# Start of the adaLN kernel: split modulation weights, batch 0's modulation rows computed directly on all partitions, and the remaining modulation and state-matrix set-up moved behind the first normalisation

A Trainium2 kernel in Tile, reviewed for correctness before it was run.

## The reference

~~~python
import numpy as np
import jax
import jax.numpy as jnp
def _softmax(x, axis=-1):
    return jax.nn.softmax(x, axis=axis)
def _gelu(x):
    return jax.nn.gelu(x, approximate=True)
def _silu(x):
    return jax.nn.silu(x)
def _sigmoid(x):
    return jax.nn.sigmoid(x)
def _layernorm(x, axis=-1, eps=1e-05):
    m = jnp.mean(x, axis=axis, keepdims=True)
    v = jnp.var(x, axis=axis, keepdims=True)
    return (x - m) / jnp.sqrt(v + eps)
def _scatter_add(tgt, idx, src, axis=0):
    return tgt.at[idx].add(src)
def _segment_sum(src, seg, n):
    return jax.ops.segment_sum(src, seg, n)
kernel_name = 'mk_adaln_d1_jaxref_r4_ea2fef'
def setup_inputs(seed: int=0):
    np.random.seed(seed)
    _w = jnp.asarray
    def _L0_attn_setup():
        import jax, jax.numpy as jnp
        import numpy as np
        D_MODEL, D_STATE, D_CONV, EXPAND = (256, 16, 4, 2)
        D_INNER = EXPAND * D_MODEL
        B, L = (2, 1024)
        LN_EPS = 1e-05
        def _layernorm(x, gamma, beta):
            mu = jnp.mean(x, axis=-1, keepdims=True)
            var = jnp.mean(jnp.square(x - mu), axis=-1, keepdims=True)
            return (x - mu) * jax.lax.rsqrt(var + LN_EPS) * gamma + beta
        def _causal_depthwise_conv(xp, conv_w, conv_b):
            lhs = jnp.pad(xp.transpose(0, 2, 1), ((0, 0), (0, 0), (D_CONV - 1, 0)))
            out = jax.lax.conv_general_dilated(lhs, conv_w, window_strides=(1,), padding='VALID', dimension_numbers=('NCH', 'OIH', 'NCH'), feature_group_count=D_INNER)
            return out.transpose(0, 2, 1) + conv_b
        key = jax.random.key(seed)
        ks = jax.random.split(key, 6)
        x = jax.random.normal(ks[0], (B, L, D_MODEL), dtype=jnp.float32)
        ln_gamma = jnp.ones((D_MODEL,), jnp.float32)
        ln_beta = jnp.zeros((D_MODEL,), jnp.float32)
        W_in = jax.random.normal(ks[1], (2 * D_INNER, D_MODEL), jnp.float32) / np.sqrt(D_MODEL).astype(np.float32)
        conv_w = jax.random.normal(ks[2], (D_INNER, 1, D_CONV), jnp.float32) * 0.1
        conv_b = jnp.zeros((D_INNER,), jnp.float32)
        W_out = jax.random.normal(ks[3], (D_MODEL, D_INNER), jnp.float32) / np.sqrt(D_INNER).astype(np.float32)
        A = jnp.eye(D_STATE, dtype=jnp.float32)
        Bm = jax.random.normal(ks[4], (D_STATE, D_INNER), jnp.float32) * 0.01
        Cm = jax.random.normal(ks[5], (D_STATE, D_INNER), jnp.float32) * 0.01
        return dict(x=x, ln_gamma=ln_gamma, ln_beta=ln_beta, W_in=W_in, conv_w=conv_w, conv_b=conv_b, W_out=W_out, A=A, Bm=Bm, Cm=Cm)
    _L0_attn_in = _L0_attn_setup()
    def _L0_ffn_setup():
        import jax, jax.numpy as jnp
        import numpy as np
        E, H, I = (8, 256, 1024)
        B, S = (4, 512)
        key = jax.random.key(seed)
        k0, k1, k2, k3 = jax.random.split(key, 4)
        s = 0.02
        return {'hidden_states': jax.random.normal(k0, (B, S, H), dtype=jnp.float32), 'w1': jax.random.normal(k1, (E, H, I), dtype=jnp.float32) * s, 'b1': jnp.zeros((E, I), dtype=jnp.float32), 'w2': jax.random.normal(k2, (E, I, H), dtype=jnp.float32) * s, 'b2': jnp.zeros((E, H), dtype=jnp.float32), 'wr': jax.random.normal(k3, (H, E), dtype=jnp.float32) * s, 'br': jnp.zeros((E,), dtype=jnp.float32)}
    _L0_ffn_in = _L0_ffn_setup()
    _L0_c = _w((lambda *s: np.random.randn(*s).astype(np.float32) * 0.05)(8, 256))
    _L0_wmod = _w((lambda *s: np.random.randn(*s).astype(np.float32) * 0.05)(256, 6 * 256) * 256 ** (-0.5))
    _d = {'L0_attn_x': _L0_attn_in['x'], 'L0_attn_ln_gamma': _L0_attn_in['ln_gamma'], 'L0_attn_ln_beta': _L0_attn_in['ln_beta'], 'L0_attn_W_in': _L0_attn_in['W_in'], 'L0_attn_conv_w': _L0_attn_in['conv_w'], 'L0_attn_conv_b': _L0_attn_in['conv_b'], 'L0_attn_W_out': _L0_attn_in['W_out'], 'L0_attn_A': _L0_attn_in['A'], 'L0_attn_Bm': _L0_attn_in['Bm'], 'L0_attn_Cm': _L0_attn_in['Cm'], 'L0_ffn_w1': _L0_ffn_in['w1'], 'L0_ffn_b1': _L0_ffn_in['b1'], 'L0_ffn_w2': _L0_ffn_in['w2'], 'L0_ffn_b2': _L0_ffn_in['b2'], 'L0_ffn_wr': _L0_ffn_in['wr'], 'L0_ffn_br': _L0_ffn_in['br'], 'L0_c': _L0_c, 'L0_wmod': _L0_wmod}
    _x0 = _d['L0_attn_x']
    _d['L0_attn_x'] = jax.random.normal(jax.random.fold_in(jax.random.key(seed), 1), (8, 512, 256), dtype=_x0.dtype)
    del _x0
    return _d
def reference(L0_attn_x, L0_attn_ln_gamma, L0_attn_ln_beta, L0_attn_W_in, L0_attn_conv_w, L0_attn_conv_b, L0_attn_W_out, L0_attn_A, L0_attn_Bm, L0_attn_Cm, L0_ffn_w1, L0_ffn_b1, L0_ffn_w2, L0_ffn_b2, L0_ffn_wr, L0_ffn_br, L0_c, L0_wmod):
    def _L0_attn_ref(x, ln_gamma, ln_beta, W_in, conv_w, conv_b, W_out, A, Bm, Cm):
        import jax, jax.numpy as jnp
        import numpy as np
        D_MODEL, D_STATE, D_CONV, EXPAND = (256, 16, 4, 2)
        D_INNER = EXPAND * D_MODEL
        B, L = (2, 1024)
        LN_EPS = 1e-05
        def _layernorm(x, gamma, beta):
            mu = jnp.mean(x, axis=-1, keepdims=True)
            var = jnp.mean(jnp.square(x - mu), axis=-1, keepdims=True)
            return (x - mu) * jax.lax.rsqrt(var + LN_EPS) * gamma + beta
        def _causal_depthwise_conv(xp, conv_w, conv_b):
            lhs = jnp.pad(xp.transpose(0, 2, 1), ((0, 0), (0, 0), (D_CONV - 1, 0)))
            out = jax.lax.conv_general_dilated(lhs, conv_w, window_strides=(1,), padding='VALID', dimension_numbers=('NCH', 'OIH', 'NCH'), feature_group_count=D_INNER)
            return out.transpose(0, 2, 1) + conv_b
        xn = _layernorm(x, ln_gamma, ln_beta)
        xz = jnp.einsum('bld,ed->ble', xn, W_in)
        x_part, z = jnp.split(xz, 2, axis=-1)
        x_conv = jax.nn.silu(_causal_depthwise_conv(x_part, conv_w, conv_b))
        u_seq = x_part.transpose(1, 0, 2)
        xc_seq = x_conv.transpose(1, 0, 2)
        z_seq = z.transpose(1, 0, 2)
        def step(state, inp):
            u_t, xc_t, z_t = inp
            state = state @ A.T + u_t @ Bm.T
            out = (xc_t + state @ Cm) * jax.nn.sigmoid(z_t)
            return (state, out)
        state0 = jnp.zeros((x.shape[0], D_STATE), x.dtype)
        _, ys = jax.lax.scan(step, state0, (u_seq, xc_seq, z_seq))
        y = ys.transpose(1, 0, 2)
        residual = jnp.einsum('bli,di->bld', y, W_out)
        return x + residual
    def _L0_ffn_ref(hidden_states, w1, b1, w2, b2, wr, br):
        import jax, jax.numpy as jnp
        import numpy as np
        E, H, I = (8, 256, 1024)
        B, S = (4, 512)
        b, s, h = hidden_states.shape
        x = hidden_states.reshape(-1, h)
        logits = x @ wr + br
        probs = jax.nn.softmax(logits, axis=-1)
        top_p, top_i = jax.lax.top_k(probs, 2)
        gate = top_p[:, 0] / (top_p[:, 0] + top_p[:, 1])
        top1 = top_i[:, 0]
        out = jnp.zeros_like(x)
        n_experts = w1.shape[0]
        for e in range(n_experts):
            hmid = jax.nn.gelu(x @ w1[e] + b1[e], approximate=False)
            hout = hmid @ w2[e] + b2[e]
            mask = top1 == e
            out = out + jnp.where(mask[:, None], hout * gate[:, None], 0.0)
        return out.reshape(b, s, h)
    x = L0_attn_x
    mod = (_silu(L0_c) @ L0_wmod).reshape(L0_c.shape[0], 6, 1, -1)
    sa, ca, ga, sb, cb, gb = (mod[:, 0], mod[:, 1], mod[:, 2], mod[:, 3], mod[:, 4], mod[:, 5])
    ga = (2 * (ga >= 0) - 1) * jnp.maximum(jnp.abs(ga), 0.25)
    gb = (2 * (gb >= 0) - 1) * jnp.maximum(jnp.abs(gb), 0.25)
    h = _layernorm(x, axis=-1) * (1 + ca) + sa
    x = x + ga * _L0_attn_ref(h, L0_attn_ln_gamma, L0_attn_ln_beta, L0_attn_W_in, L0_attn_conv_w, L0_attn_conv_b, L0_attn_W_out, L0_attn_A, L0_attn_Bm, L0_attn_Cm)
    h = _layernorm(x, axis=-1) * (1 + cb) + sb
    x = x + gb * _L0_ffn_ref(h, L0_ffn_w1, L0_ffn_b1, L0_ffn_w2, L0_ffn_b2, L0_ffn_wr, L0_ffn_br)
    return x
_drawn_inputs = setup_inputs
def setup_inputs(seed=0):
    import zlib
    import numpy as np
    out = dict(_drawn_inputs(seed))
    spreads = {'L0_attn_ln_gamma': (1.0, 0.6),
     'L0_attn_ln_beta': (0.0, 0.1),
     'L0_attn_conv_b': (0.0, 0.8),
     'L0_ffn_b1': (0.0, 0.8),
     'L0_ffn_b2': (0.0, 0.594),
     'L0_ffn_br': (0.0, 0.466)}
    factors = {'L0_attn_conv_w': 3.804, 'L0_ffn_w1': 3.851, 'L0_ffn_w2': 3.584, 'L0_ffn_wr': 3.064}
    for name, (base, spread) in spreads.items():
        noise = np.random.default_rng([zlib.crc32(name.encode()), seed]).standard_normal(out[name].shape)
        drawn = base * np.exp(spread * noise) if base else spread * noise
        out[name] = jnp.asarray(drawn.astype(out[name].dtype))
    for name, factor in factors.items():
        out[name] = (out[name] * factor).astype(out[name].dtype)
    return out
~~~

## The kernel before

This version passed the check below.

~~~python
from contextlib import ExitStack
import concourse.bass as bass
import concourse.tile as tile
from concourse import mybir
from concourse.masks import make_identity
from concourse.bass_types import dram_disjoint_views
from concourse._compat import with_exitstack
FP = mybir.dt.float32
I32 = mybir.dt.int32
AF = mybir.ActivationFunctionType
ALU = mybir.AluOpType
AX = mybir.AxisListType
PSUM = bass.MemoryType.PSUM
DRAM = bass.MemoryType.DRAM
P = 128
EPS = 1e-5
BLK = 256
OWN = 260
PAR = {}
_at = 0
for _name, _n in (
    ("b1", 64), ("bmT", 64), ("conv_w", 16), ("wr", 16), ("cT", 16),
    ("conv_b", 4), ("gamma", 2), ("beta", 2),
):
    PAR[_name] = (_at, _at + _n)
    _at += _n
NPAR = _at
@with_exitstack
def adaln_mamba_moe_kernel(
    ctx: ExitStack,
    tc: tile.TileContext,
    x: bass.AP,
    par: bass.AP,
    w_inT: bass.AP,
    w_outT: bass.AP,
    aa: bass.AP,
    cm: bass.AP,
    w1: bass.AP,
    w2: bass.AP,
    b2: bass.AP,
    br: bass.AP,
    wmod: bass.AP,
    out: bass.AP,
):
    nc = tc.nc
    B, L, D = x.shape
    DI = w_outT.shape[0]
    DS = cm.shape[0]
    E, _, FF = w1.shape
    TAPS = 4
    KD = D // P
    KI = DI // P
    KF = FF // P
    NT = L // P
    STEPS = L.bit_length() - 1
    TOK = B * L
    NB = TOK // P
    NBLK = TOK // BLK + E - 1
    JB = BLK // P
    assert 1 << STEPS == L and D == 2 * P
    cpool = ctx.enter_context(tc.tile_pool(name="const", bufs=1))
    dpool = ctx.enter_context(tc.tile_pool(name="scratch", bufs=1, space=DRAM))
    ident = cpool.tile([P, P], FP, name="ident")
    make_identity(nc, ident)
    nhalf = cpool.tile([P, NT], FP, name="nhalf")
    nc.gpsimd.memset(nhalf, -0.5)
    prio = cpool.tile([P, E], FP, name="prio")
    for e in range(E):
        nc.gpsimd.memset(prio[:, e : e + 1], float(E - e))
    pt = cpool.tile([P, NPAR], FP, name="pt")
    nc.sync.dma_start(out=pt, in_=par)
    def view(name, pattern=None, **kw):
        lo, hi = PAR[name]
        v = pt[:, lo:hi]
        return v.rearrange(pattern, **kw) if pattern else v
    bmT = view("bmT", "p (k s) -> p k s", s=DS)
    cw = view("conv_w", "p (k t) -> p k t", t=TAPS)
    cb_ = view("conv_b")
    wr = view("wr", "p (k e) -> p k e", e=E)
    cT = view("cT", "p (k b) -> p k b", b=B)
    gamma, beta = view("gamma"), view("beta")
    at = cpool.tile([DS, STEPS, 2, DS], FP, name="at")
    nc.sync.dma_start(out=at[:, 0], in_=aa)
    cmt = cpool.tile([DS, DI], FP, name="cmt")
    nc.sync.dma_start(out=cmt, in_=cm)
    brt = cpool.tile([P, E], FP, name="brt")
    nc.sync.dma_start(out=brt, in_=br.partition_broadcast(P))
    lower = cpool.tile([P, P], FP, name="lower")
    nc.gpsimd.memset(lower, 1.0)
    nc.gpsimd.affine_select(
        out=lower, in_=lower, pattern=[[1, P]], compare_op=ALU.is_gt, fill=0.0,
        base=0, channel_multiplier=-1,
    )
    ones = cpool.tile([P, P], FP, name="ones")
    nc.gpsimd.memset(ones, 1.0)
    tok = cpool.tile([P, NB], I32, name="tok")
    nc.gpsimd.iota(tok, pattern=[[P, NB]], base=0, channel_multiplier=1)
    run = cpool.tile([P, E], FP, name="run")
    for e in range(E):
        nc.gpsimd.memset(run[:, e : e + 1], float(e * TOK))
    iblk = cpool.tile([1, NBLK], I32, name="iblk")
    nc.gpsimd.iota(iblk, pattern=[[1, NBLK]], base=0, channel_multiplier=0)
    iblkf = cpool.tile([1, NBLK], FP, name="iblkf")
    nc.vector.tensor_copy(iblkf, iblk)
    NIDS = E * TOK + BLK
    ROW = OWN + 3 * D
    ids_d = dpool.tile([NIDS, 1], I32, name="ids_d")
    id_views = dram_disjoint_views(ids_d, NB)
    xp_d = dpool.tile([TOK + BLK, ROW], FP, name="xp_d")
    fill = cpool.tile([P, NIDS // P], I32, name="fill")
    nc.gpsimd.iota(fill, pattern=[[1, NIDS // P]], base=0, channel_multiplier=NIDS // P)
    nc.vector.tensor_single_scalar(fill, fill, BLK - 1, op=ALU.bitwise_and)
    nc.vector.tensor_single_scalar(fill, fill, TOK, op=ALU.add)
    zero = cpool.tile([P, ROW], FP, name="zero")
    nc.vector.memset(zero, 0.0)
    modT = cpool.tile([P, 4, B], FP, name="modT")
    mod_d = dpool.tile([B, 3 * D], FP, name="mod_d")
    modb_d = dpool.tile([B, 3 * D], FP, name="modb_d")
    CH, SP = 4, 32
    NC = L // CH
    CSTEPS = NC.bit_length() - 1
    with tc.tile_pool(name="wa", bufs=1) as wa, tc.tile_pool(
        name="a4", bufs=4
    ) as a4, tc.tile_pool(name="a3", bufs=3) as a3, tc.tile_pool(
        name="a2", bufs=2
    ) as a2, tc.tile_pool(name="a1", bufs=1) as a1, tc.tile_pool(
        name="sm", bufs=4
    ) as sm, tc.tile_pool(name="ps_t", bufs=2, space=PSUM) as ps_t, tc.tile_pool(
        name="ps_x", bufs=3, space=PSUM
    ) as ps_x, tc.tile_pool(name="ps_s", bufs=1, space=PSUM) as ps_s, tc.tile_pool(
        name="ps_o", bufs=2, space=PSUM
    ) as ps_o:
        def load_x(b):
            xt = a4.tile([P, NT, D], FP, name="xt")
            nc.sync.dma_start(out=xt, in_=x[b].rearrange("(n p) d -> p n d", p=P))
            return xt
        wm = wa.tile([P, KD, 6 * D], FP, name="wm")
        nc.sync.dma_start(out=wm, in_=wmod.rearrange("(k p) n -> p k n", p=P))
        xts = {0: load_x(0)}
        wi = wa.tile([P, KD, 2 * DI], FP, name="wi")
        nc.sync.dma_start(out=wi, in_=w_inT.rearrange("(k p) n -> p k n", p=P))
        xts[1] = load_x(1)
        wo = wa.tile([P, KI, D], FP, name="wo")
        nc.sync.dma_start(out=wo, in_=w_outT.rearrange("(k p) n -> p k n", p=P))
        nc.sync.dma_start(out=ids_d.rearrange("(p c) o -> p (c o)", p=P), in_=fill)
        for j in range(JB):
            nc.sync.dma_start(out=xp_d[TOK + j * P : TOK + (j + 1) * P, :], in_=zero)
        ct = wa.tile([P, KD, B], FP, name="ct")
        nc.scalar.activation(ct, cT, AF.Tanh, scale=0.5)
        sT = wa.tile([P, KD, B], FP, name="sT")
        nc.vector.scalar_tensor_tensor(sT, ct, 1.0, cT, ALU.add, ALU.mult)
        nc.vector.tensor_scalar(sT, sT, 0.5, None, ALU.mult)
        mod = wa.tile([B, 6, D], FP, name="mod")
        for i, which in enumerate((0, 1, 2, 4, 3, 5)):
            pm = ps_o.tile([B, D], FP, name="pm", tag="po")
            for k in range(KD):
                nc.tensor.matmul(
                    pm, lhsT=sT[:, k, :], rhs=wm[:, k, which * D : (which + 1) * D],
                    start=(k == 0), stop=(k == KD - 1),
                )
            if which in (0, 3):
                nc.vector.tensor_copy(mod[:, i], pm)
            elif which in (1, 4):
                nc.vector.tensor_scalar(mod[:, i], pm, 1.0, None, ALU.add)
            else:
                gate = sm.tile([B, D], FP, name="gate", bufs=1)
                nc.vector.tensor_copy(gate, pm)
                mag = sm.tile([B, D], FP, name="mag", bufs=1)
                nc.vector.scalar_tensor_tensor(mag, gate, -1.0, gate, ALU.mult, ALU.max)
                nc.vector.tensor_scalar(mag, mag, 0.25, None, ALU.max)
                nc.vector.tensor_scalar(gate, gate, 0.0, 2.0, ALU.is_ge, ALU.mult)
                nc.vector.scalar_tensor_tensor(
                    mod[:, i], gate, -1.0, mag, ALU.add, ALU.mult
                )
            if i == 2:
                nc.sync.dma_start(
                    out=mod_d, in_=mod[:, 0:3, :].rearrange("b i d -> b (i d)")
                )
        nc.sync.dma_start(out=modb_d, in_=mod[:, 3:6, :].rearrange("b i d -> b (i d)"))
        pf = ps_o.tile([P, 4, B], FP, name="pf", tag="po")
        for m in range(4):
            for k in range(KD):
                nc.tensor.matmul(
                    pf[:, m], lhsT=wm[:, k, 3 * D + m * P : 3 * D + (m + 1) * P],
                    rhs=sT[:, k, :], start=(k == 0), stop=(k == KD - 1),
                )
        nc.vector.tensor_copy(modT[:, 0:2], pf[:, 0:2])
        nc.vector.tensor_scalar(modT[:, 2:4], pf[:, 2:4], 1.0, None, ALU.add)
        for j in range(STEPS - 1):
            pa = ps_s.tile([DS, 2, DS], FP, name="pa", tag="ps")
            for s in range(2):
                nc.tensor.matmul(
                    pa[:, s], lhsT=at[:, j, 1 - s], rhs=at[:, j, s], start=True, stop=True
                )
            nc.vector.tensor_copy(at[:, j + 1], pa)
        i16 = ident[0:DS, 0:DS]
        a3t = wa.tile([DS, DS], FP, name="a3t")
        pa3 = ps_s.tile([DS, DS], FP, name="pa3", tag="ps")
        nc.tensor.matmul(pa3, lhsT=at[:, 0, 1], rhs=at[:, 1, 0], start=True, stop=True)
        nc.vector.tensor_copy(a3t, pa3)
        power = [i16, at[:, 0, 0], at[:, 1, 0], a3t, at[:, 2, 0]]
        lt = wa.tile([DS, CH, P], FP, name="lt")
        nc.vector.memset(lt, 0.0)
        for i in range(CH):
            for j in range(i + 1):
                nc.vector.tensor_copy(lt[:, i, j * SP : j * SP + DS], power[i - j])
            nc.vector.tensor_copy(lt[:, i, DS : 2 * DS], power[i + 1])
        pq = ps_s.tile([P, CH, DS], FP, name="pq", tag="ps")
        for i in range(CH):
            nc.tensor.matmul(pq[:, i], lhsT=lt[:, i, :], rhs=i16, start=True, stop=True)
        lq = wa.tile([P, CH, DS], FP, name="lq")
        nc.vector.tensor_copy(lq, pq)
        wb = wa.tile([P, 2 * DS], FP, name="wb")
        nc.vector.memset(wb, 0.0)
        nc.vector.tensor_copy(wb[:, DS:], lq[:, CH - 1, :])
        lx = wa.tile([DS, CSTEPS, 2 * DS], FP, name="lx")
        nc.vector.memset(lx, 0.0)
        nc.vector.tensor_copy(lx[:, :, DS:], at[:, 2 : 2 + CSTEPS, 0, :])
        ix = wa.tile([DS, 2 * DS], FP, name="ix")
        nc.vector.memset(ix, 0.0)
        nc.vector.tensor_copy(ix[:, DS:], i16)
        pm2 = ps_s.tile([2 * DS, CSTEPS, 2 * DS], FP, name="pm2", tag="ps")
        for j in range(CSTEPS):
            nc.tensor.matmul(pm2[:, j], lhsT=lx[:, j, :], rhs=ix, start=True, stop=True)
        lm = wa.tile([2 * DS, CSTEPS, 2 * DS], FP, name="lm")
        nc.vector.tensor_copy(lm, pm2)
        wx = wa.tile([P, KI, D], FP, name="wx")
        for g in range(KI // 2):
            pw = ps_t.tile([P, 2, D], FP, name="pw", tag="tp")
            for i in range(2):
                for k in range(KD):
                    nc.tensor.transpose(
                        pw[:, i, k * P : (k + 1) * P],
                        wi[:, k, (2 * g + i) * P : (2 * g + i + 1) * P], ident,
                    )
            nc.scalar.copy(wx[:, 2 * g : 2 * g + 2, :], pw)
        bw = wa.tile([P, KD, SP], FP, name="bw")
        nc.vector.memset(bw, 0.0)
        pb = ps_s.tile([P, KD, DS], FP, name="pb", tag="ps")
        for k in range(KD):
            for j in range(KI):
                nc.tensor.matmul(
                    pb[:, k], lhsT=wx[:, j, k * P : (k + 1) * P], rhs=bmT[:, j, :],
                    start=(j == 0), stop=(j == KI - 1),
                )
        nc.vector.tensor_copy(bw[:, :, 0:DS], pb)
        def stats(src, b, which):
            mv = sm.tile([P, NT, 2], FP, name=f"mv{which}_{b}", tag=f"mv{which}", bufs=2)
            for n in range(NT):
                st = sm.tile([P, nc.vector.BN_STATS_DIM], FP, name=f"st{which}_{b}_{n}", tag="st")
                nc.vector.bn_stats(st, src[:, n, :])
                nc.vector.bn_aggr(mv[:, n, :], st)
            ve = sm.tile([P, NT], FP, name=f"ve{which}_{b}", tag="ve")
            nc.vector.tensor_scalar(ve, mv[:, :, 1], EPS, None, ALU.add)
            rs = sm.tile([P, NT], FP, name=f"rs{which}_{b}", tag=f"rs{which}", bufs=2)
            nc.gpsimd.tensor_tensor(rs, ve, nhalf, ALU.pow)
            nm = sm.tile([P, NT], FP, name=f"nm{which}_{b}", tag=f"nm{which}", bufs=2)
            nc.vector.scalar_tensor_tensor(nm, mv[:, :, 0], -1.0, rs, ALU.mult, ALU.mult)
            return rs, nm
        def normed(dst, src, rs, nm):
            for n in range(NT):
                nc.scalar.activation(
                    dst[:, n, :], src[:, n, :], AF.Identity,
                    bias=nm[:, n : n + 1], scale=rs[:, n : n + 1],
                )
        def rows(v):
            return v.unsqueeze(1).to_broadcast([P, NT, D])
        def to_features(dst, src, scale, shift, name):
            for k in range(KD):
                tp = ps_t.tile([P, L], FP, name=f"tp_{name}_{k}", tag="tp")
                for n in range(NT):
                    nc.tensor.transpose(
                        tp[:, n * P : (n + 1) * P], src[:, n, k * P : (k + 1) * P], ident
                    )
                nc.scalar.activation(
                    dst[:, k, :], tp, AF.Identity, bias=shift(k), scale=scale(k)
                )
        def project(xnT, b, chunk):
            px = ps_x.tile([P, L], FP, name=f"px_{b}_{chunk}", tag="px")
            for k in range(KD):
                nc.tensor.matmul(
                    px, lhsT=wi[:, k, chunk * P : (chunk + 1) * P], rhs=xnT[:, k, :],
                    start=(k == 0), stop=(k == KD - 1),
                )
            return px
        def stage_norm(b):
            xt = xts.pop(b)
            bc = a4.tile([P, 3, D], FP, name="bc")
            nc.sync.dma_start(
                out=bc, in_=mod_d[b].rearrange("(i d) -> i d", d=D).partition_broadcast(P)
            )
            nc.sync.dma_start(
                out=xp_d[b * L : (b + 1) * L, OWN:ROW], in_=modb_d[b].partition_broadcast(L)
            )
            if b + 2 < B:
                xts[b + 2] = load_x(b + 2)
            xh = a2.tile([P, NT, D], FP, name="xh")
            normed(xh, xt, *stats(xt, b, 0))
            h = a4.tile([P, NT, D], FP, name="h")
            nc.vector.tensor_tensor(h, xh, rows(bc[:, 1, :]), ALU.mult)
            nc.vector.tensor_tensor(h, h, rows(bc[:, 0, :]), ALU.add)
            xn = a2.tile([P, NT, D], FP, name="xn", tag="xh")
            normed(xn, h, *stats(h, b, 1))
            xnT = a3.tile([P, KD, L], FP, name="xnT")
            to_features(
                xnT, xn, lambda k: gamma[:, k : k + 1], lambda k: beta[:, k : k + 1], f"a{b}"
            )
            return dict(b=b, xt=xt, bc=bc, h=h, xnT=xnT)
        def stage_conv(t):
            b, xnT = t["b"], t["xnT"]
            pv = ps_s.tile([P, NC], FP, name=f"pv_{b}", tag="ps")
            for i in range(CH):
                for k in range(KD):
                    nc.tensor.matmul(
                        pv[i * SP : (i + 1) * SP, :], lhsT=bw[:, k, :],
                        rhs=xnT[:, k, :].rearrange("p (c i) -> p i c", i=CH)[:, i, :],
                        start=(k == 0), stop=(k == KD - 1),
                    )
            v = a2.tile([P, NC], FP, name="v")
            nc.vector.tensor_copy(v, pv)
            ca = v[0:SP, :]
            for j in range(-1, CSTEPS):
                gap = 1 if j < 0 else 1 << j
                pd = ps_s.tile([SP, NC], FP, name=f"pd_{b}_{j}", tag="ps")
                if j < 0:
                    nc.tensor.matmul(
                        pd[:, gap:], lhsT=wb, rhs=v[:, : NC - gap], start=True, stop=True
                    )
                else:
                    nc.tensor.matmul(
                        pd[:, gap:], lhsT=lm[:, j, :], rhs=ca[:, : NC - gap],
                        start=True, stop=True,
                    )
                nc.vector.tensor_tensor(ca[:, gap:], ca[:, gap:], pd[:, gap:], ALU.add)
            pst = ps_s.tile([DS, L], FP, name=f"pst_{b}", tag="ps")
            for i in range(CH):
                nc.tensor.matmul(
                    pst.rearrange("p (c i) -> p i c", i=CH)[:, i, :], lhsT=lq[:, i, :], rhs=v,
                    start=True, stop=True,
                )
            s = a2.tile([DS, L], FP, name="s")
            nc.scalar.copy(s, pst)
            u = a2.tile([P, KI, TAPS - 1 + L], FP, name="u")
            nc.gpsimd.memset(u[:, :, 0 : TAPS - 1], 0.0)
            sv = a2.tile([P, KI, L], FP, name="sv")
            for j in range(KI):
                px = project(xnT, b, j)
                nc.scalar.copy(u[:, j, TAPS - 1 :], px)
                cv = a3.tile([P, L], FP, name="cv")
                nc.scalar.activation(
                    cv, px, AF.Identity, bias=cb_[:, j : j + 1], scale=cw[:, j, TAPS - 1 : TAPS]
                )
                for tap in range(TAPS - 2, -1, -1):
                    nc.vector.scalar_tensor_tensor(
                        cv, u[:, j, tap : tap + L], cw[:, j, tap : tap + 1], cv,
                        ALU.mult, ALU.add,
                    )
                nc.scalar.activation(sv[:, j, :], cv, AF.Silu)
            t.update(s=s, sv=sv)
        def stage_out(t):
            b, xnT, s, sv, h, bc, xt = (t[k] for k in ("b", "xnT", "s", "sv", "h", "bc", "xt"))
            y2 = a2.tile([P, KI, L], FP, name="y2")
            for j in range(KI):
                tz = a3.tile([P, L], FP, name="tz")
                nc.scalar.activation(tz, project(xnT, b, KI + j), AF.Tanh, scale=0.5)
                pc = ps_x.tile([P, L], FP, name=f"pc_{b}_{j}", tag="px")
                nc.tensor.matmul(
                    pc, lhsT=cmt[:, j * P : (j + 1) * P], rhs=s, start=True, stop=True
                )
                nc.vector.tensor_tensor(sv[:, j, :], sv[:, j, :], pc, ALU.add)
                nc.vector.scalar_tensor_tensor(
                    y2[:, j, :], tz, 1.0, sv[:, j, :], ALU.add, ALU.mult
                )
            xr = a2.tile([P, NT, OWN], FP, name="xr")
            x1 = xr[:, :, 0:D]
            for g in range(NT // 2):
                po = ps_o.tile([P, 2, D], FP, name="po", tag="po")
                for i in range(2):
                    n = 2 * g + i
                    for j in range(KI):
                        nc.tensor.matmul(
                            po[:, i, :], lhsT=y2[:, j, n * P : (n + 1) * P], rhs=wo[:, j, :],
                            start=(j == 0), stop=(j == KI - 1),
                        )
                nc.vector.scalar_tensor_tensor(
                    x1[:, 2 * g : 2 * g + 2, :], po, 0.5, h[:, 2 * g : 2 * g + 2, :],
                    ALU.mult, ALU.add,
                )
            nc.vector.tensor_tensor(x1, x1, rows(bc[:, 2, :]), ALU.mult)
            nc.vector.tensor_tensor(x1, x1, xt, ALU.add)
            t.update(xr=xr)
        def stage_route(t):
            b, xr = t["b"], t["xr"]
            x1 = xr[:, :, 0:D]
            xh2 = a2.tile([P, NT, D], FP, name="xh2", tag="xh")
            rs, nm = stats(x1, b, 2)
            normed(xh2, x1, rs, nm)
            nc.vector.tensor_copy(xr[:, :, D], rs)
            nc.vector.tensor_copy(xr[:, :, D + 1], nm)
            h2 = a2.tile([P, KD, L], FP, name="h2")
            to_features(
                h2, xh2, lambda k: modT[:, 2 + k, b : b + 1], lambda k: modT[:, k, b : b + 1],
                f"b{b}",
            )
            pl = ps_o.tile([P, NT, E], FP, name="pl", tag="po")
            for n in range(NT):
                for k in range(KD):
                    nc.tensor.matmul(
                        pl[:, n, :], lhsT=h2[:, k, n * P : (n + 1) * P], rhs=wr[:, k, :],
                        start=(k == 0), stop=(k == KD - 1),
                    )
            lg = sm.tile([P, NT, E], FP, name="lg")
            nc.vector.tensor_tensor(
                lg, pl, brt.unsqueeze(1).to_broadcast([P, NT, E]), ALU.add
            )
            top = sm.tile([P, NT, 8], FP, name="top")
            for n in range(NT):
                nc.vector.max(top[:, n, :], lg[:, n, :])
            eq = sm.tile([P, NT, E], FP, name="eq")
            nc.vector.tensor_tensor(
                eq, lg, top[:, :, 0:1].to_broadcast([P, NT, E]), ALU.is_equal
            )
            nc.vector.tensor_tensor(
                eq, eq, prio.unsqueeze(1).to_broadcast([P, NT, E]), ALU.mult
            )
            first = sm.tile([P, NT, 1], FP, name="first")
            nc.vector.tensor_reduce(first, eq, AX.X, ALU.max)
            oh = sm.tile([P, NT, E], FP, name="oh")
            nc.vector.tensor_tensor(oh, eq, first.to_broadcast([P, NT, E]), ALU.is_equal)
            gt = sm.tile([P, NT, 1], FP, name="gt")
            nc.vector.tensor_tensor(gt, top[:, :, 0:1], top[:, :, 1:2], ALU.subtract)
            nc.scalar.activation(gt, gt, AF.Tanh, scale=0.5)
            nc.vector.tensor_scalar(
                xr[:, :, D + 2], gt[:, :, 0], 0.5, 0.5, ALU.mult, ALU.add
            )
            nc.vector.memset(xr[:, :, D + 3 : OWN], 0.0)
            nc.sync.dma_start(
                out=xp_d[b * L : (b + 1) * L, 0:OWN].rearrange("(n p) c -> p n c", p=P), in_=xr
            )
            pk = ps_o.tile([P, 2, NT, E], FP, name="pk", tag="po")
            for i, m in enumerate((lower, ones)):
                nc.tensor.matmul(
                    pk[:, i].rearrange("p n e -> p (n e)"), lhsT=m,
                    rhs=oh.rearrange("p n e -> p (n e)"), start=True, stop=True,
                )
            at_ = sm.tile([P, NT, E], FP, name="at_")
            for n in range(NT):
                nc.vector.tensor_tensor(at_[:, n, :], pk[:, 0, n, :], run, ALU.add)
                nc.vector.tensor_tensor(run, run, pk[:, 1, n, :], ALU.add)
            nc.vector.tensor_tensor(at_, at_, oh, ALU.mult)
            rowf = sm.tile([P, NT, 1], FP, name="rowf")
            nc.vector.tensor_reduce(rowf, at_, AX.X, ALU.add)
            row = sm.tile([P, NT], I32, name="row")
            nc.vector.tensor_copy(row, rowf[:, :, 0])
            for n in range(NT):
                nc.gpsimd.indirect_dma_start(
                    out=id_views[b * NT + n],
                    out_offset=bass.IndirectOffsetOnAxis(ap=row[:, n : n + 1], axis=0),
                    in_=tok[:, b * NT + n : b * NT + n + 1], in_offset=None,
                    bounds_check=E * TOK - 1, oob_is_err=False,
                )
        live = {}
        for step in range(B + 3):
            if step >= 3:
                stage_route(live.pop(step - 3))
            if 2 <= step < B + 2:
                stage_out(live[step - 2])
            if 1 <= step < B + 1:
                stage_conv(live[step - 1])
            if step < B:
                live[step] = stage_norm(step)
    with tc.tile_pool(name="tab", bufs=1) as tab, tc.tile_pool(
        name="wts", bufs=3
    ) as wts, tc.tile_pool(name="blk", bufs=4) as blk, tc.tile_pool(
        name="g", bufs=2
    ) as gp, tc.tile_pool(name="ps_r", bufs=2, space=PSUM) as ps_r, tc.tile_pool(
        name="ps_h", bufs=4, space=PSUM
    ) as ps_h, tc.tile_pool(name="ps_y", bufs=2, space=PSUM) as ps_y:
        cum = tab.tile([1, E], FP, name="cum")
        cnt = tab.tile([1, E], I32, name="cnt")
        cntf = tab.tile([1, E], FP, name="cntf")
        for e in range(E):
            nc.vector.tensor_scalar(
                cntf[:, e : e + 1], run[0:1, e : e + 1], float(BLK - 1 - e * TOK), None, ALU.add
            )
        nc.vector.tensor_copy(cnt, cntf)
        nc.vector.tensor_single_scalar(
            cnt, cnt, BLK.bit_length() - 1, op=ALU.logical_shift_right
        )
        nc.vector.tensor_copy(cum, cnt)
        for e in range(1, E):
            nc.vector.tensor_tensor(
                cum[:, e : e + 1], cum[:, e : e + 1], cum[:, e - 1 : e], ALU.add
            )
        done = tab.tile([1, NBLK, E], FP, name="done")
        nc.vector.tensor_tensor(
            done, cum.unsqueeze(1).to_broadcast([1, NBLK, E]),
            iblkf.unsqueeze(2).to_broadcast([1, NBLK, E]), ALU.is_le,
        )
        ef = tab.tile([1, NBLK, 1], FP, name="ef")
        nc.vector.tensor_reduce(ef, done, AX.X, ALU.add)
        nc.vector.tensor_tensor(
            done, done, cum.unsqueeze(1).to_broadcast([1, NBLK, E]), ALU.mult
        )
        of = tab.tile([1, NBLK, 1], FP, name="of")
        nc.vector.tensor_reduce(of, done, AX.X, ALU.max)
        nc.vector.tensor_tensor(of[:, :, 0], iblkf, of[:, :, 0], ALU.subtract)
        nc.vector.tensor_scalar(of, of, float(BLK), None, ALU.mult)
        nc.vector.scalar_tensor_tensor(of, ef, float(TOK), of, ALU.mult, ALU.add)
        nc.vector.tensor_scalar(of, of, float(E * TOK), None, ALU.min)
        nc.vector.tensor_scalar(ef, ef, float(E - 1), None, ALU.min)
        ei = tab.tile([1, NBLK], I32, name="ei")
        nc.vector.tensor_copy(ei, ef[:, :, 0])
        oi = tab.tile([1, NBLK], I32, name="oi")
        nc.vector.tensor_copy(oi, of[:, :, 0])
        outf = dram_disjoint_views(out.rearrange("b l d -> (b l) d"), NBLK * JB)
        ids = tab.tile([P, NBLK, JB], I32, name="ids")
        def name_tokens(i):
            o = nc.sync.value_load(oi[0:1, i : i + 1], min_val=0, max_val=E * TOK)
            nc.sync.dma_start(
                out=ids[:, i, :],
                in_=ids_d[bass.ds(o, BLK), :].rearrange("(p j) o -> p (j o)", j=JB),
            )
        def fetch(i):
            e = nc.sync.value_load(ei[0:1, i : i + 1], min_val=0, max_val=E - 1)
            w1t = wts.tile([P, KD, FF], FP, name="w1t")
            nc.sync.dma_start(
                out=w1t, in_=w1[bass.ds(e, 1)].rearrange("o (k p) f -> p (o k) f", p=P)
            )
            b1t = blk.tile([P, KF], FP, name="b1t")
            nc.sync.dma_start(out=b1t, in_=par[:, bass.ds(e * KF, KF)])
            b2t = blk.tile([P, D], FP, name="b2t")
            nc.sync.dma_start(
                out=b2t, in_=b2[bass.ds(e, 1)].rearrange("o d -> (o d)").partition_broadcast(P)
            )
            w2t = wts.tile([P, KF, D], FP, name="w2t")
            nc.sync.dma_start(
                out=w2t, in_=w2[bass.ds(e, 1)].rearrange("o (k p) d -> p (o k) d", p=P)
            )
            xg = blk.tile([P, JB, ROW], FP, name="xg")
            for j in range(JB):
                nc.gpsimd.indirect_dma_start(
                    out=xg[:, j, :], out_offset=None, in_=xp_d,
                    in_offset=bass.IndirectOffsetOnAxis(ap=ids[:, i, j : j + 1], axis=0),
                    bounds_check=TOK + BLK - 1, oob_is_err=False,
                )
            return i, w1t, b1t, b2t, w2t, xg, xg[:, :, OWN:ROW]
        def features(t):
            i, w1t, b1t, b2t, w2t, xg, mg = t
            hg = gp.tile([P, JB, D], FP, name="hg")
            tp = ps_r.tile([P, KD, BLK], FP, name="tp")
            for j in range(JB):
                nc.vector.tensor_scalar(
                    hg[:, j, :], xg[:, j, 0:D], xg[:, j, D : D + 1], xg[:, j, D + 1 : D + 2],
                    ALU.mult, ALU.add,
                )
                nc.vector.tensor_tensor(hg[:, j, :], hg[:, j, :], mg[:, j, 0:D], ALU.mult)
                nc.vector.tensor_tensor(hg[:, j, :], hg[:, j, :], mg[:, j, D : 2 * D], ALU.add)
                for k in range(KD):
                    nc.tensor.transpose(
                        tp[:, k, j * P : (j + 1) * P], hg[:, j, k * P : (k + 1) * P], ident
                    )
            hT = gp.tile([P, KD, BLK], FP, name="hT")
            nc.vector.tensor_copy(hT, tp)
            return hT
        def layer1(t, hT):
            i, w1t, b1t, b2t, w2t, xg, mg = t
            gl = gp.tile([P, KF, BLK], FP, name="gl")
            for f in range(KF):
                ph = ps_h.tile([P, BLK], FP, name="ph")
                for k in range(KD):
                    nc.tensor.matmul(
                        ph, lhsT=w1t[:, k, f * P : (f + 1) * P], rhs=hT[:, k, :],
                        start=(k == 0), stop=(k == KD - 1),
                    )
                nc.scalar.activation(gl[:, f, :], ph, AF.Gelu, bias=b1t[:, f : f + 1])
            return gl
        def layer2(t, gl):
            i, w1t, b1t, b2t, w2t, xg, mg = t
            ot = gp.tile([P, JB, D], FP, name="ot")
            for j in range(JB):
                py = ps_y.tile([P, D], FP, name="py")
                for f in range(KF):
                    nc.tensor.matmul(
                        py, lhsT=gl[:, f, j * P : (j + 1) * P], rhs=w2t[:, f, :],
                        start=(f == 0), stop=(f == KF - 1),
                    )
                nc.vector.tensor_tensor(ot[:, j, :], py, b2t, ALU.add)
                nc.vector.tensor_tensor(ot[:, j, :], ot[:, j, :], mg[:, j, 2 * D : 3 * D], ALU.mult)
                nc.vector.scalar_tensor_tensor(
                    ot[:, j, :], ot[:, j, :], xg[:, j, D + 2 : D + 3], xg[:, j, 0:D],
                    ALU.mult, ALU.add,
                )
                nc.gpsimd.indirect_dma_start(
                    out=outf[i * JB + j],
                    out_offset=bass.IndirectOffsetOnAxis(ap=ids[:, i, j : j + 1], axis=0),
                    in_=ot[:, j, :], in_offset=None, bounds_check=TOK - 1, oob_is_err=False,
                )
        AHEAD = 2
        got = []
        for i in range(4):
            name_tokens(i)
        for i in range(AHEAD):
            got.append(fetch(i))
        for i in range(4, NBLK):
            name_tokens(i)
        hT = features(got[0])
        pending = None
        for i in range(NBLK):
            if i + AHEAD < NBLK:
                got.append(fetch(i + AHEAD))
            nxt = features(got[i + 1]) if i + 1 < NBLK else None
            gl = layer1(got[i], hT)
            if pending is not None:
                layer2(*pending)
            pending = (got[i], gl)
            hT = nxt
        layer2(*pending)
def _chunks(a):
    import numpy as np
    a = a.reshape(-1, P, *a.shape[1:])
    return np.moveaxis(a, 1, 0).reshape(P, -1)
def kernel(**inputs):
    import numpy as np
    import concourse.bacc as bacc
    from concourse.bass_utils import run_bass_kernel_spmd
    v = {k: np.asarray(a) for k, a in inputs.items()}
    b1 = v["L0_ffn_b1"]
    parts = {
        "b1": _chunks(np.ascontiguousarray(b1.reshape(-1))),
        "bmT": _chunks(v["L0_attn_Bm"].T),
        "conv_w": _chunks(v["L0_attn_conv_w"][:, 0, :]),
        "conv_b": _chunks(v["L0_attn_conv_b"]),
        "wr": _chunks(v["L0_ffn_wr"]),
        "cT": _chunks(v["L0_c"].T),
        "gamma": _chunks(v["L0_attn_ln_gamma"]),
        "beta": _chunks(v["L0_attn_ln_beta"]),
    }
    a = v["L0_attn_A"]
    arrays = {
        "x": v["L0_attn_x"],
        "par": np.concatenate([parts[k] for k in PAR], axis=1),
        "w_inT": v["L0_attn_W_in"].T,
        "w_outT": v["L0_attn_W_out"].T,
        "aa": np.stack([a, a.T], axis=1),
        "cm": v["L0_attn_Cm"],
        "w1": v["L0_ffn_w1"],
        "w2": v["L0_ffn_w2"],
        "b2": v["L0_ffn_b2"],
        "br": v["L0_ffn_br"],
        "wmod": v["L0_wmod"],
    }
    arrays = {f"in_{k}": np.ascontiguousarray(t) for k, t in arrays.items()}
    nc = bacc.Bacc("TRN2", target_bir_lowering=False, num_devices=1)
    args = [
        nc.dram_tensor(k, t.shape, mybir.dt.from_np(t.dtype), kind="ExternalInput").ap()
        for k, t in arrays.items()
    ]
    args.append(
        nc.dram_tensor("out_0", v["L0_attn_x"].shape, FP, kind="ExternalOutput").ap()
    )
    with tile.TileContext(nc) as tc:
        adaln_mamba_moe_kernel(tc, *args)
    r = run_bass_kernel_spmd(nc, [arrays], core_ids=[0])
    return r.results[0]["out_0"]
~~~

## The change

The change shortens the path to the first layer norm. `wmod` is loaded in two halves with batch 0's `x` between them. Batch 0's shift, scale and gate rows are produced on all 128 partitions by a matmul whose stationary operand repeats column 0 of `sT`, so that batch 0 no longer waits for a trip through `mod_d` in DRAM. One helper, `three`, now produces each shift/scale/gate triple; `vectors()` and `states()` run after `stage_norm(0)`, and the copy of the second triple into `xp_d` moves to `stage_out`.

~~~diff
--- before.py
+++ after.py
@@ -133,11 +133,18 @@
         def load_x(b):
             xt = a4.tile([P, NT, D], FP, name="xt")
             nc.sync.dma_start(out=xt, in_=x[b].rearrange("(n p) d -> p n d", p=P))
             return xt
-        wm = wa.tile([P, KD, 6 * D], FP, name="wm")
-        nc.sync.dma_start(out=wm, in_=wmod.rearrange("(k p) n -> p k n", p=P))
-        xts = {0: load_x(0)}
+        wmh = []
+        for half in range(2):
+            w = wa.tile([P, KD, 3 * D], FP, name=f"wm{half}")
+            nc.sync.dma_start(
+                out=w,
+                in_=wmod[:, half * 3 * D : (half + 1) * 3 * D].rearrange("(k p) n -> p k n", p=P),
+            )
+            wmh.append(w)
+            if half == 0:
+                xts = {0: load_x(0)}
         wi = wa.tile([P, KD, 2 * DI], FP, name="wi")
         nc.sync.dma_start(out=wi, in_=w_inT.rearrange("(k p) n -> p k n", p=P))
         xts[1] = load_x(1)
         wo = wa.tile([P, KI, D], FP, name="wo")
@@ -149,102 +156,111 @@
         nc.scalar.activation(ct, cT, AF.Tanh, scale=0.5)
         sT = wa.tile([P, KD, B], FP, name="sT")
         nc.vector.scalar_tensor_tensor(sT, ct, 1.0, cT, ALU.add, ALU.mult)
         nc.vector.tensor_scalar(sT, sT, 0.5, None, ALU.mult)
-        mod = wa.tile([B, 6, D], FP, name="mod")
-        for i, which in enumerate((0, 1, 2, 4, 3, 5)):
-            pm = ps_o.tile([B, D], FP, name="pm", tag="po")
+        def three(dst, lhs, half, rows_):
+            w = wmh[half]
+            pm = ps_x.tile([rows_, 2 * D], FP, name=f"pm{half}_{rows_}", tag="px")
+            pg = ps_x.tile([rows_, D], FP, name=f"pg{half}_{rows_}", tag="px")
             for k in range(KD):
                 nc.tensor.matmul(
-                    pm, lhsT=sT[:, k, :], rhs=wm[:, k, which * D : (which + 1) * D],
+                    pm, lhsT=lhs[:, k, :], rhs=w[:, k, 0 : 2 * D],
                     start=(k == 0), stop=(k == KD - 1),
                 )
-            if which in (0, 3):
-                nc.vector.tensor_copy(mod[:, i], pm)
-            elif which in (1, 4):
-                nc.vector.tensor_scalar(mod[:, i], pm, 1.0, None, ALU.add)
-            else:
-                gate = sm.tile([B, D], FP, name="gate", bufs=1)
-                nc.vector.tensor_copy(gate, pm)
-                mag = sm.tile([B, D], FP, name="mag", bufs=1)
-                nc.vector.scalar_tensor_tensor(mag, gate, -1.0, gate, ALU.mult, ALU.max)
-                nc.vector.tensor_scalar(mag, mag, 0.25, None, ALU.max)
-                nc.vector.tensor_scalar(gate, gate, 0.0, 2.0, ALU.is_ge, ALU.mult)
-                nc.vector.scalar_tensor_tensor(
-                    mod[:, i], gate, -1.0, mag, ALU.add, ALU.mult
-                )
-            if i == 2:
-                nc.sync.dma_start(
-                    out=mod_d, in_=mod[:, 0:3, :].rearrange("b i d -> b (i d)")
-                )
-        nc.sync.dma_start(out=modb_d, in_=mod[:, 3:6, :].rearrange("b i d -> b (i d)"))
-        pf = ps_o.tile([P, 4, B], FP, name="pf", tag="po")
-        for m in range(4):
             for k in range(KD):
                 nc.tensor.matmul(
-                    pf[:, m], lhsT=wm[:, k, 3 * D + m * P : 3 * D + (m + 1) * P],
-                    rhs=sT[:, k, :], start=(k == 0), stop=(k == KD - 1),
-                )
-        nc.vector.tensor_copy(modT[:, 0:2], pf[:, 0:2])
-        nc.vector.tensor_scalar(modT[:, 2:4], pf[:, 2:4], 1.0, None, ALU.add)
-        for j in range(STEPS - 1):
-            pa = ps_s.tile([DS, 2, DS], FP, name="pa", tag="ps")
-            for s in range(2):
-                nc.tensor.matmul(
-                    pa[:, s], lhsT=at[:, j, 1 - s], rhs=at[:, j, s], start=True, stop=True
-                )
-            nc.vector.tensor_copy(at[:, j + 1], pa)
-        i16 = ident[0:DS, 0:DS]
-        a3t = wa.tile([DS, DS], FP, name="a3t")
-        pa3 = ps_s.tile([DS, DS], FP, name="pa3", tag="ps")
-        nc.tensor.matmul(pa3, lhsT=at[:, 0, 1], rhs=at[:, 1, 0], start=True, stop=True)
-        nc.vector.tensor_copy(a3t, pa3)
-        power = [i16, at[:, 0, 0], at[:, 1, 0], a3t, at[:, 2, 0]]
-        lt = wa.tile([DS, CH, P], FP, name="lt")
-        nc.vector.memset(lt, 0.0)
-        for i in range(CH):
-            for j in range(i + 1):
-                nc.vector.tensor_copy(lt[:, i, j * SP : j * SP + DS], power[i - j])
-            nc.vector.tensor_copy(lt[:, i, DS : 2 * DS], power[i + 1])
-        pq = ps_s.tile([P, CH, DS], FP, name="pq", tag="ps")
-        for i in range(CH):
-            nc.tensor.matmul(pq[:, i], lhsT=lt[:, i, :], rhs=i16, start=True, stop=True)
-        lq = wa.tile([P, CH, DS], FP, name="lq")
-        nc.vector.tensor_copy(lq, pq)
-        wb = wa.tile([P, 2 * DS], FP, name="wb")
-        nc.vector.memset(wb, 0.0)
-        nc.vector.tensor_copy(wb[:, DS:], lq[:, CH - 1, :])
-        lx = wa.tile([DS, CSTEPS, 2 * DS], FP, name="lx")
-        nc.vector.memset(lx, 0.0)
-        nc.vector.tensor_copy(lx[:, :, DS:], at[:, 2 : 2 + CSTEPS, 0, :])
-        ix = wa.tile([DS, 2 * DS], FP, name="ix")
-        nc.vector.memset(ix, 0.0)
-        nc.vector.tensor_copy(ix[:, DS:], i16)
-        pm2 = ps_s.tile([2 * DS, CSTEPS, 2 * DS], FP, name="pm2", tag="ps")
-        for j in range(CSTEPS):
-            nc.tensor.matmul(pm2[:, j], lhsT=lx[:, j, :], rhs=ix, start=True, stop=True)
-        lm = wa.tile([2 * DS, CSTEPS, 2 * DS], FP, name="lm")
-        nc.vector.tensor_copy(lm, pm2)
-        wx = wa.tile([P, KI, D], FP, name="wx")
-        for g in range(KI // 2):
-            pw = ps_t.tile([P, 2, D], FP, name="pw", tag="tp")
-            for i in range(2):
+                    pg, lhsT=lhs[:, k, :], rhs=w[:, k, 2 * D :],
+                    start=(k == 0), stop=(k == KD - 1),
+                )
+            nc.vector.tensor_copy(dst[:, 0], pm[:, 0:D])
+            nc.vector.tensor_scalar(dst[:, 1], pm[:, D:], 1.0, None, ALU.add)
+            gate = sm.tile([P, D], FP, name="gate", bufs=1)[0:rows_, :]
+            nc.vector.tensor_copy(gate, pg)
+            mag = sm.tile([P, D], FP, name="mag", bufs=1)[0:rows_, :]
+            nc.vector.scalar_tensor_tensor(mag, gate, -1.0, gate, ALU.mult, ALU.max)
+            nc.vector.tensor_scalar(mag, mag, 0.25, None, ALU.max)
+            nc.vector.tensor_scalar(gate, gate, 0.0, 2.0, ALU.is_ge, ALU.mult)
+            nc.vector.scalar_tensor_tensor(dst[:, 2], gate, -1.0, mag, ALU.add, ALU.mult)
+        s0 = wa.tile([P, KD, P], FP, name="s0")
+        nc.vector.tensor_copy(s0, sT[:, :, 0:1].to_broadcast([P, KD, P]))
+        bc0 = a4.tile([P, 3, D], FP, name="bc0", tag="bc")
+        three(bc0, s0, 0, P)
+        def vectors():
+            mod = wa.tile([B, 6, D], FP, name="mod")
+            for half, to in ((0, mod_d), (1, modb_d)):
+                three(mod[:, 3 * half : 3 * half + 3], sT, half, B)
+                nc.sync.dma_start(
+                    out=to, in_=mod[:, 3 * half : 3 * half + 3, :].rearrange("b i d -> b (i d)")
+                )
+            pf = ps_o.tile([P, 4, B], FP, name="pf", tag="po")
+            for m in range(4):
                 for k in range(KD):
-                    nc.tensor.transpose(
-                        pw[:, i, k * P : (k + 1) * P],
-                        wi[:, k, (2 * g + i) * P : (2 * g + i + 1) * P], ident,
-                    )
-            nc.scalar.copy(wx[:, 2 * g : 2 * g + 2, :], pw)
-        bw = wa.tile([P, KD, SP], FP, name="bw")
-        nc.vector.memset(bw, 0.0)
-        pb = ps_s.tile([P, KD, DS], FP, name="pb", tag="ps")
-        for k in range(KD):
-            for j in range(KI):
-                nc.tensor.matmul(
-                    pb[:, k], lhsT=wx[:, j, k * P : (k + 1) * P], rhs=bmT[:, j, :],
-                    start=(j == 0), stop=(j == KI - 1),
-                )
-        nc.vector.tensor_copy(bw[:, :, 0:DS], pb)
+                    nc.tensor.matmul(
+                        pf[:, m], lhsT=wmh[1][:, k, m * P : (m + 1) * P],
+                        rhs=sT[:, k, :], start=(k == 0), stop=(k == KD - 1),
+                    )
+            nc.vector.tensor_copy(modT[:, 0:2], pf[:, 0:2])
+            nc.vector.tensor_scalar(modT[:, 2:4], pf[:, 2:4], 1.0, None, ALU.add)
+        def states():
+            for j in range(STEPS - 1):
+                pa = ps_s.tile([DS, 2, DS], FP, name="pa", tag="ps")
+                for s in range(2):
+                    nc.tensor.matmul(
+                        pa[:, s], lhsT=at[:, j, 1 - s], rhs=at[:, j, s], start=True, stop=True
+                    )
+                nc.vector.tensor_copy(at[:, j + 1], pa)
+            i16 = ident[0:DS, 0:DS]
+            a3t = wa.tile([DS, DS], FP, name="a3t")
+            pa3 = ps_s.tile([DS, DS], FP, name="pa3", tag="ps")
+            nc.tensor.matmul(pa3, lhsT=at[:, 0, 1], rhs=at[:, 1, 0], start=True, stop=True)
+            nc.vector.tensor_copy(a3t, pa3)
+            power = [i16, at[:, 0, 0], at[:, 1, 0], a3t, at[:, 2, 0]]
+            lt = wa.tile([DS, CH, P], FP, name="lt")
+            nc.vector.memset(lt, 0.0)
+            for i in range(CH):
+                for j in range(i + 1):
+                    nc.vector.tensor_copy(lt[:, i, j * SP : j * SP + DS], power[i - j])
+                nc.vector.tensor_copy(lt[:, i, DS : 2 * DS], power[i + 1])
+            pq = ps_s.tile([P, CH, DS], FP, name="pq", tag="ps")
+            for i in range(CH):
+                nc.tensor.matmul(pq[:, i], lhsT=lt[:, i, :], rhs=i16, start=True, stop=True)
+            lq = wa.tile([P, CH, DS], FP, name="lq")
+            nc.vector.tensor_copy(lq, pq)
+            wb = wa.tile([P, 2 * DS], FP, name="wb")
+            nc.vector.memset(wb, 0.0)
+            nc.vector.tensor_copy(wb[:, DS:], lq[:, CH - 1, :])
+            lx = wa.tile([DS, CSTEPS, 2 * DS], FP, name="lx")
+            nc.vector.memset(lx, 0.0)
+            nc.vector.tensor_copy(lx[:, :, DS:], at[:, 2 : 2 + CSTEPS, 0, :])
+            ix = wa.tile([DS, 2 * DS], FP, name="ix")
+            nc.vector.memset(ix, 0.0)
+            nc.vector.tensor_copy(ix[:, DS:], i16)
+            pm2 = ps_s.tile([2 * DS, CSTEPS, 2 * DS], FP, name="pm2", tag="ps")
+            for j in range(CSTEPS):
+                nc.tensor.matmul(pm2[:, j], lhsT=lx[:, j, :], rhs=ix, start=True, stop=True)
+            lm = wa.tile([2 * DS, CSTEPS, 2 * DS], FP, name="lm")
+            nc.vector.tensor_copy(lm, pm2)
+            wx = wa.tile([P, KI, D], FP, name="wx")
+            for g in range(KI // 2):
+                pw = ps_t.tile([P, 2, D], FP, name="pw", tag="tp")
+                for i in range(2):
+                    for k in range(KD):
+                        nc.tensor.transpose(
+                            pw[:, i, k * P : (k + 1) * P],
+                            wi[:, k, (2 * g + i) * P : (2 * g + i + 1) * P], ident,
+                        )
+                nc.scalar.copy(wx[:, 2 * g : 2 * g + 2, :], pw)
+            bw = wa.tile([P, KD, SP], FP, name="bw")
+            nc.vector.memset(bw, 0.0)
+            pb = ps_s.tile([P, KD, DS], FP, name="pb", tag="ps")
+            for k in range(KD):
+                for j in range(KI):
+                    nc.tensor.matmul(
+                        pb[:, k], lhsT=wx[:, j, k * P : (k + 1) * P], rhs=bmT[:, j, :],
+                        start=(j == 0), stop=(j == KI - 1),
+                    )
+            nc.vector.tensor_copy(bw[:, :, 0:DS], pb)
+            return lq, wb, lm, bw
         def stats(src, b, which):
             mv = sm.tile([P, NT, 2], FP, name=f"mv{which}_{b}", tag=f"mv{which}", bufs=2)
             for n in range(NT):
                 st = sm.tile([P, nc.vector.BN_STATS_DIM], FP, name=f"st{which}_{b}_{n}", tag="st")
@@ -284,15 +300,15 @@
                 )
             return px
         def stage_norm(b):
             xt = xts.pop(b)
-            bc = a4.tile([P, 3, D], FP, name="bc")
-            nc.sync.dma_start(
-                out=bc, in_=mod_d[b].rearrange("(i d) -> i d", d=D).partition_broadcast(P)
-            )
-            nc.sync.dma_start(
-                out=xp_d[b * L : (b + 1) * L, OWN:ROW], in_=modb_d[b].partition_broadcast(L)
-            )
+            if b == 0:
+                bc = bc0
+            else:
+                bc = a4.tile([P, 3, D], FP, name="bc")
+                nc.sync.dma_start(
+                    out=bc, in_=mod_d[b].rearrange("(i d) -> i d", d=D).partition_broadcast(P)
+                )
             if b + 2 < B:
                 xts[b + 2] = load_x(b + 2)
             xh = a2.tile([P, NT, D], FP, name="xh")
             normed(xh, xt, *stats(xt, b, 0))
@@ -370,8 +386,11 @@
                 nc.vector.tensor_tensor(sv[:, j, :], sv[:, j, :], pc, ALU.add)
                 nc.vector.scalar_tensor_tensor(
                     y2[:, j, :], tz, 1.0, sv[:, j, :], ALU.add, ALU.mult
                 )
+            nc.sync.dma_start(
+                out=xp_d[b * L : (b + 1) * L, OWN:ROW], in_=modb_d[b].partition_broadcast(L)
+            )
             xr = a2.tile([P, NT, OWN], FP, name="xr")
             x1 = xr[:, :, 0:D]
             for g in range(NT // 2):
                 po = ps_o.tile([P, 2, D], FP, name="po", tag="po")
@@ -468,8 +487,11 @@
             if 1 <= step < B + 1:
                 stage_conv(live[step - 1])
             if step < B:
                 live[step] = stage_norm(step)
+            if step == 0:
+                vectors()
+                lq, wb, lm, bw = states()
     with tc.tile_pool(name="tab", bufs=1) as tab, tc.tile_pool(
         name="wts", bufs=3
     ) as wts, tc.tile_pool(name="blk", bufs=4) as blk, tc.tile_pool(
         name="g", bufs=2
~~~

## The check

The check is the build for the chip, then a run in the instruction-level simulator with its race detector on. The run must end, and the outputs must be finite and agree with the reference within bounds. The ways it can end:

A. it passes
B. a data race: two accesses to the same memory (SBUF, PSUM or DRAM) that nothing orders, a PSUM bank conflict among them
C. a semaphore race: a wait that different increments can meet, or an increment or clear that is not ordered with a wait and can change what the wait sees
D. deadlock or hang: instructions wait on each other for ever, whether the build finds the cycle, the simulator stops, or the run times out
E. NaN or inf turns up in an output or on the way
F. wrong values: finite, but they differ from the reference by more than the check allows
G. a read of memory that was never written or still holds another tile's data, or an access out of bounds
H. the build refuses the kernel: no space, an operand or instruction that the hardware rules do not allow, or a check of the builder such as low-precision accumulation
I. the chip stops the program with an error

## The review, before the run

**Layout of the second triple (least trust).** The old loop ran `for i, which in enumerate((0, 1, 2, 4, 3, 5))`. Slot 3 of `mod` was therefore chunk 4 (`1 + cb`), slot 4 was chunk 3 (`sb`), and slot 5 was the gate. `modb_d` held [1+cb, sb, gb].

The new `three(mod[:, 3 * half : 3 * half + 3], sT, half, B)` writes `dst[:, 0]` from `pm[:, 0:D]` and `dst[:, 1]` from `pm[:, D:]` plus 1.0. For half 1 the weight columns start at 3D, so `dst[:, 0]` is `sb` and `dst[:, 1]` is `1 + cb`. `modb_d` now holds [sb, 1+cb, gb].

The rows reach `xp_d[..., OWN:ROW]` unpermuted and come back as `mg = xg[:, :, OWN:ROW]`. No hunk touches `features`, which still multiplies by `mg[:, j, 0:D]` and adds `mg[:, j, D : 2 * D]`. Scale and shift are exchanged for every expert input.

Size of the error:
- `silu(c)` is about 0.025 and `wmod` about 0.003, so over 256 terms `sb` and `cb` are about 0.001.
- The expert input becomes xhat·0.001 + 1, nearly the same vector of ones for every token, instead of about xhat.
- Pre-activations have a spread near 1.5 either way but are mostly unrelated to the right ones. Layer 2 gives values near 2.
- After the gate (at least 0.25 in magnitude) and the top-2 weight, the output is off by about 0.3 to 0.4 where it should be of order 1. No plausible bound admits that.
- Everything stays finite.

**First triple.** Half 0 gives [sa, 1+ca, ga]. `stage_norm` multiplies by `bc[:, 1, :]` and adds `bc[:, 0, :]`, and `stage_out` uses `bc[:, 2, :]`. This agrees, for `bc0` and for `mod_d`.

**Routing.** `pf` reads `wmh[1]` columns m·P, the old 3D + m·P. `modT` is unchanged, so tokens still go to the right experts.

**PSUM.** `pm` is 512 fp32, exactly one 2 KiB bank by the Trainium skill's page "PSUM — Partial Sum Buffer". `pm` and `pg` use separate slots of tag `px`. Banks are 2 + 3 + 1 + 2 = 8, as before. Each accumulation group of `pm` and `pg` starts and stops over KD = 2.

**Slots and order.** `px` first takes three pairs, each read out before reuse; `stage_norm(0)` needs no `px`. `gate` and `mag` have one slot, each use finishing before the next call. `bc0` carries tag `bc` (4 slots, about three batches live). `tp` and `ps` users follow program order. No cycle found.

**Tags of the halves.** Names `wm0` and `wm1` should give separate slots. Even one shared slot would only delay half 1, since the last reader of half 0 does not depend on it.

**DRAM order.** `mod_d` and `modb_d` are written in step 0. Their first reads are in `stage_norm(1)` at step 1 and `stage_out` at step 2. Tile tracks both. The moved write to `xp_d` touches columns apart from those `stage_route` writes, and the gathers follow both in program order.

**Closures.** `lq, wb, lm, bw = states()` is bound at step 0; `stage_conv` first runs at step 1. `a3t`, `lt`, `wx` and the other set-up tiles are used only inside `states`.

**Space.** `s0` adds 1 KiB per partition. The first phase totals about 202 KiB against the roughly 208 KiB usable by the Trainium skill's page "SBUF — State Buffer".

**Shapes and uninitialised reads.** `sT[:, :, 0:1].to_broadcast([P, KD, P])` fills `s0`. `gate[0:rows_]` is written before it is read. All six slots of `mod` are written.

**Numerics.** The gate formula is the old one, and batch 0's matmul sums the same products.

Chances: A 2%, B 1%, C 0.5%, D 2%, E 0.5%, F 91%, G 1%, H 1.5%, I 0.5%.

Forecast: F

## The result

The version gave wrong values.

~~~text
output 0 (8, 512, 256): relative error 3.638e-01 (under 2e-2 is asked for); farthest at (5, 457, 217): 3.309849500656128 for 0.8050814867019653
~~~

## The repair

A later version passed the same check. Against the failing version:

~~~diff
--- before.py
+++ after.py
@@ -171,8 +171,8 @@
                     pg, lhsT=lhs[:, k, :], rhs=w[:, k, 2 * D :],
                     start=(k == 0), stop=(k == KD - 1),
                 )
-            nc.vector.tensor_copy(dst[:, 0], pm[:, 0:D])
-            nc.vector.tensor_scalar(dst[:, 1], pm[:, D:], 1.0, None, ALU.add)
+            nc.vector.tensor_copy(dst[:, half], pm[:, 0:D])
+            nc.vector.tensor_scalar(dst[:, 1 - half], pm[:, D:], 1.0, None, ALU.add)
             gate = sm.tile([P, D], FP, name="gate", bufs=1)[0:rows_, :]
             nc.vector.tensor_copy(gate, pg)
             mag = sm.tile([P, D], FP, name="mag", bufs=1)[0:rows_, :]
~~~

## Why

**The fault.** Two ends of one DRAM buffer stopped agreeing on the order of its columns.

The passing version filled the second triple through `for i, which in enumerate((0, 1, 2, 4, 3, 5))`. Slot 3 of `mod` took chunk 4, to which 1.0 was added (`1 + cb`). Slot 4 took chunk 3 (`sb`) and slot 5 the gate. `modb_d` held [1 + cb, sb, gb].

The changed version calls `three(mod[:, 3 * half : 3 * half + 3], sT, half, B)` for both halves. For half 1 the weights are columns 3D to 6D of `wmod`, so `pm[:, 0:D]` is chunk 3 and `pm[:, D:]` is chunk 4. These lines then place them in natural order:

- `nc.vector.tensor_copy(dst[:, 0], pm[:, 0:D])`
- `nc.vector.tensor_scalar(dst[:, 1], pm[:, D:], 1.0, None, ALU.add)`

`modb_d` becomes [sb, 1 + cb, gb].

**How it reaches the output.** `stage_out` copies the rows unpermuted into `xp_d[..., OWN:ROW]`. The gather brings them back as `xg[:, :, OWN:ROW]`, called `mg`. `features` was not changed. It still multiplies by `mg[:, j, 0:D]` and adds `mg[:, j, D : 2 * D]`.

Every token's expert input is therefore xhat·sb + (1 + cb) instead of xhat·(1 + cb) + sb. By the input scales `sb` and `cb` are about 0.001. The input is then close to all ones for every token, where it should be close to xhat.

The MoE hidden layer works on nearly the same vector for all tokens, so the FFN term is mostly unrelated to the right one. The gate on that term is at least 0.25 in magnitude. The tool's relative error of 3.638e-01, against 2e-2 allowed, is of the size that follows. The farthest point lies in batch 5, so the damage is not confined to batch 0, the one batch that takes the new `bc0` path.

The first triple stays right, since `stage_norm` and `stage_out` read `bc` as shift, scale, gate. By the code, routing also stays right: `modT` comes from its own matmuls into `pf`, whose order did not change.

**The repair.** It changes exactly those two lines, to `dst[:, half]` for `pm[:, 0:D]` and `dst[:, 1 - half]` for the sum with 1.0.

- For half 0 the indices are 0 and 1, as before, so `bc0` and `mod_d` keep their contents.
- For half 1 they are 1 and 0, so slot 3 holds `1 + cb` and slot 4 holds `sb`, the order that `features` reads.

This cures the fault at its source. Nothing else differs between the failing and the passing version, so the repair has no unrelated lines. The split load of `wmod`, the broadcast matmul for `bc0`, the moved `vectors()` and `states()`, and the moved write to `xp_d` all remain in the version that passed.

Exchanging the two slices of `mg` in `features` should serve equally well (not run).

**Not settled.** The message gives one aggregate and one element. It does not show how the error spreads over tokens or experts. No run read back `modb_d` or the routing, so the intermediate values above come from the code and the input scales.

## On a chip

The fault would do the same harm on a chip: the instructions compute a finite, wrong expert input, and no ordering or hardware rule is involved. This rests on the code alone; no chip run is shown.

## The review in hindsight

The review was right and named the cause as well as the letter. The deciding step was to read the tuple `(0, 1, 2, 4, 3, 5)` in the removed loop as a buffer layout, then to follow that layout to a reader outside the diff: "No hunk touches `features`, which still multiplies by `mg[:, j, 0:D]` and adds `mg[:, j, D : 2 * D]`."

It also checked the first triple separately and found its readers in natural order. That explains why one helper was correct for one half and wrong for the other.

Its estimate of an error of about 0.3 to 0.4 against values of order 1 fits the reported 3.638e-01. Its safe findings on slots, PSUM, DRAM order and space concern code that the repair left alone, in a version that passed.

## What to carry to other kernels

When two code paths are folded into one helper, write down the column order of each buffer before and after, and compare it with every reader, unchanged ones included. An odd index order in a removed loop, such as `(0, 1, 2, 4, 3, 5)`, can be the layout that a later stage depends on. A helper that is right for one buffer shows nothing about the other: here the first triple was read as shift, scale and the second as scale, shift.
